# A change to a kernel

A Trainium2 kernel in raw Bass. Each change is traced through the code before it is run; then its result is given, and at the end why.

## The inputs

The reference program's inputs, by name, type and shape:

~~~text
x: float32 [128, 64, 256]
itok_B_0_7: int32 [128]
itok_B_34_63: int32 [128]
fside_Bx16xSxS_0: float32 [128, 16, 64, 64]
condB_safetyscore: float32 [128]
itok_B_0_2: int32 [128]
mask_Bx1xSxS_bk0: bool [128, 1, 64, 64]
L0_cond_Wi: float32 [8, 256, 1024]
L0_cond_bi: float32 [8, 1024]
L0_cond_Wo: float32 [8, 1024, 256]
L0_cond_bo: float32 [8, 256]
L0_cond_gamma: float32 [8, 256]
L0_cond_beta: float32 [8, 256]
L1_cond_W_ada: float32 [256, 512]
L1_cond_b_ada: float32 [512]
L1_cond_Wq: float32 [256, 256]
L1_cond_bq: float32 [256]
L1_cond_Wk: float32 [256, 256]
L1_cond_bk: float32 [256]
L1_cond_Wv: float32 [256, 256]
L1_cond_bv: float32 [256]
L1_cond_Wo: float32 [256, 256]
L1_cond_bo: float32 [256]
L1_cond_W1: float32 [256, 1024]
L1_cond_b1: float32 [1024]
L1_cond_W2: float32 [1024, 256]
L1_cond_b2: float32 [256]
L1_cond_g2: float32 [256]
L1_cond_beta2: float32 [256]
L2_cond_U: float32 [256, 32]
L2_cond_V: float32 [256, 32]
L2_cond_safety_bias: float32 [256]
L2_cond_gate_w1: float32 [64, 256]
L2_cond_gate_b1: float32 [64]
L2_cond_gate_w2: float32 [1, 64]
L2_cond_gate_b2: float32 [1]
L2_cond_resp_w: float32 [256, 32]
L2_cond_resp_b: float32 [256]
L3_cond_w1_nr: float32 [256, 256]
L3_cond_b1_nr: float32 [256]
L3_cond_w2_nr: float32 [256, 256]
L3_cond_b2_nr: float32 [256]
L3_cond_w1_tsr: float32 [256, 256]
L3_cond_b1_tsr: float32 [256]
L3_cond_w2_tsr: float32 [256, 256]
L3_cond_b2_tsr: float32 [256]
L3_cond_w1_sr: float32 [256, 512]
L3_cond_b1_sr: float32 [512]
L3_cond_w2_sr: float32 [512, 256]
L3_cond_b2_sr: float32 [256]
L3_cond_w3_sr: float32 [256, 256]
L3_cond_b3_sr: float32 [256]
L3_cond_gamma: float32 [256]
L3_cond_beta: float32 [256]
~~~

## The kernel

This version passes the check below. Parts that the changes do not touch are left out, as marked.

~~~python
from contextlib import ExitStack
import numpy as np
import concourse.bass as bass
from concourse import mybir
F32 = mybir.dt.float32
F32R = mybir.dt.float32r
I32 = mybir.dt.int32
U8 = mybir.dt.uint8
ACT = mybir.ActivationFunctionType
ALU = mybir.AluOpType
X = mybir.AxisListType.X
P = 128
B, S, D = 128, 64, 256
E, FF = 8, 1024
NH, HD = 16, 16
R = 32
QS = 4
RING = 8
LEAD = 3
PAIRS = QS * S // P
TQ = QS * S
KC = D // P
FC = FF // P
NQ = B // QS
CLS = 4
# ... lines 26 to 38 left out
CONST_W = _n
# ... lines 40 to 46 left out
COLS_W = _n
# ... lines 48 to 95 left out
def build(nc, inp, const, out):
    ctx = ExitStack()
    with ctx:
# ... lines 99 to 106 left out
        cst = sb("cst", [P, CONST_W])
# ... lines 108 to 125 left out
        ident = k("ident")
# ... lines 127 to 167 left out
        rstd = sb("rstd", [P, PAIRS])
        neg_mean = sb("neg_mean", [P, PAIRS])
        shift = sb("shift", [P, PAIRS])
# ... lines 171 to 179 left out
        yout = sb("yout", [P, PAIRS, D])
        VW = HD + 1
        shared = sb("shared", [P, 3 * E * D + PAIRS * 2 * NH])
        erows = shared[:, 0:3 * E * D].rearrange("p (w e d) -> p w e d", w=3, e=E)
# ... lines 184 to 198 left out
        ada = sb("ada", [P, PAIRS, 2 * D])
        xm = sb("xm", [P, PAIRS, D])
# ... lines 201 to 239 left out
        b_ada = ht[:, :, :].rearrange("p a d -> p (a d)")
        emb = ht[:, :, :].rearrange("p a d -> p (a d)")
        uv = sb("uv", [P, KC, 2 * R])
        uvt = xm[0:2 * R, 0, :]
        sel = sb("sel", [2 * R, 2, R], F32R)
        uvt_h = sb("uvt_h", [2 * R, D], F32R)
        uvt_l = sb("uvt_l", [2 * R, D], F32R)
# ... lines 247 to 250 left out
        cols_in = res[0:COLS_W, 0, 0:P]
        resp_in = res[:, 1, 0:KC * R].rearrange("p (c r) -> p c r", c=KC)
        resp_t = gate1[0:R, :]
        gs = sb("gs", [2 * R, 8])
# ... lines 255 to 261 left out
        ps = ctx.enter_context(nc.psum_tensor("ps", [P, 8, 512], F32))
        def bank(n, shape=None, **kw):
            return ps[:, n, :] if shape is None else ps[:, n, :].rearrange(shape, **kw)
# ... lines 265 to 283 left out
        def among(i, o):
            return not isinstance(i, int) or 0 <= i + o < NQ
        def apart(eng, value):
            value = eng.to_reg(value)
            eng.wait_ge(s["const_in"], 16)
            return value
# ... lines 290 to 293 left out
        def w_piece(n):
            staged = stage[:, n // 2, :].rearrange("p (k n) -> p k n", k=(KC, FC)[n // 2])
            if n < 2:
                v = (slice(None), slice(None), slice(n * FF // 2, (n + 1) * FF // 2))
            else:
                v = (slice(None), slice((n - 2) * FC // 2, (n - 1) * FC // 2))
            hi, lo = (wi, wo)[n // 2]
            return hi[v], lo[v], staged[v]
# ... lines 302 to 320 left out
        def load_ada(eng, i):
            for p in range(PAIRS):
                for b2 in range(2):
                    eng.dma_start(ada[b2 * S:(b2 + 1) * S, p, :],
                                  emb_dram[bass.ds(i * QS + 2 * p + b2, 1), :].to_broadcast([S, 2 * D]))\
                        .then_inc(s["b_ada_in"], 16)
# ... lines 327 to 342 left out
        def _(sp):
            sp.dma_start(idx[:, 0:1], inp["itok_B_0_7"].rearrange("(b o) -> b o", o=1)).then_inc(s["idx_in"], 16)
            sp.dma_start(idx[:, 1:2], inp["itok_B_0_2"].rearrange("(b o) -> b o", o=1)).then_inc(s["idx_in"], 16)
            sp.dma_start(tstep, inp["itok_B_34_63"].partition_broadcast(P)).then_inc(s["time_in"], 16)
            sp.dma_start(cols_in, inp["cols_packed"]).then_inc(s["cols_here"], 16)
            sp.dma_start(uv[:, :, 0:R], inp["L2_cond_U"].rearrange("(c p) r -> p c r", p=P)).then_inc(s["small_in"], 16)
            sp.dma_start(uv[:, :, R:2 * R], inp["L2_cond_V"].rearrange("(c p) r -> p c r", p=P)).then_inc(s["small_in"], 16)
# ... lines 350 to 359 left out
            def a_next(g):
                src = sources(sp, g + 1)
                sp.wait_ge(s["a_xT"], g + 1)
                sp.wait_ge(s["a_xb"], g + 1)
                load_quad(sp, src, x_rows, s["a_x_in"])
            def a_store(g):
                sp.wait_ge(s["a_y"], g + 1)
                sp.dma_start(l0_out[bass.ds(g * QS, QS)].rearrange("(a b) s d -> (b s) a d", b=2), yout[:, :, :])\
                    .then_inc(s["a_out"], 16)
            sp.wait_ge(s["route_ready"], 1)
            load_quad(sp, sources(sp, 0), x_rows, s["a_x_in"])
            for n in range(len(EROWS)):
                sp.dma_start(erows[:, n, :, :], inp["erows_packed"][n].partition_broadcast(P)).then_inc(s["rows_in"], 16)
            sp.dma_start(rows[:, :, :], inp["rows_packed"].partition_broadcast(P)).then_inc(s["rows_in"], 16)
            sp.dma_start(w_ada[:, :, :], inp["L1_cond_W_ada"].rearrange("(c p) n -> p c n", p=P)).then_inc(s["ada_w_in"], 16)
            sp.dma_start(b_ada, inp["L1_cond_b_ada"].partition_broadcast(P)).then_inc(s["ada_w_in"], 16)
            def fill_c():
                ends = [sp.value_load(end_i[0:1, 1, c:c + 1], min_val=1, max_val=C_TILES) for c in range(CLS)]
                for q in [n - 1 for n in ends] + [ends[-1] + j for j in range(3)]:
                    sp.dma_start(l2_out[bass.ds(q * QS, QS)].rearrange("(a b) s d -> (b s) a d", b=2),
                                 cst[:, 0:PAIRS * D].rearrange("p (a d) -> p a d", a=PAIRS)).then_inc(s["c_filled"], 16)
# ... lines 381 to 393 left out
                sp.dma_start(stage[:, 1, :].rearrange("p (k n) -> p k n", k=FC),
                             inp["L0_cond_Wo"][bass.ds(e, 1)].rearrange("a (k p) n -> p (a k) n", p=P))\
                    .then_inc(s["a_wo_in"], 16)
# ... lines 397 to 410 stand in the diff
                a_weights(e + 1)
                a_tiles(e)
            a_tiles(E - 1)
            n_a = total(sp, 0)
            sp.wait_ge(s["emb_done"], 1)
            sp.dma_start(emb_dram, emb).then_inc(s["emb_out"], 16)
            a_store(n_a)
            first = slots(sp, slot_i, 0, 0, A_SLOTS - 1, 2)
            sp.wait_ge(s["a_out"], apart(sp, (n_a + 1) * 16))
            sp.wait_ge(s["a_x_in"], apart(sp, (n_a + 2) * (16 * QS)))
            load_quad(sp, [n + QS for n in first], l0_out, s["b_x_in"])
            sp.wait_ge(s["emb_out"], 16)
            sp.wait_ge(s["b_w_in"], apart(sp, (n_a + 1) * 16))
            def b_load_x(i, src):
                if not isinstance(i, int) or i > 0:
                    sp.wait_ge(s["b_norm"], i)
                load_quad(sp, [n + QS for n in src], l0_out, s["b_x_in"])
            def b_load_w(i):
                sp.wait_ge(s["c_w_lo"], i if isinstance(i, int) else apart(sp, i))
                sp.dma_start(wc_in[:, 0:SLICE], inp["wc"][:, bass.ds(i * SLICE, SLICE)]).then_inc(s["c_w_in"], 16)
            def b_load_ada(i):
                if not isinstance(i, int) or i > 0:
                    sp.wait_ge(s["b_xm"], i)
# ... lines 434 to 437 left out
            def b_step(i):
                if among(i, 1) and (not isinstance(i, int) or i >= 0):
                    sp.wait_ge(s["b_added"], 2 * i + 2)
                    load_bias(sp, i + 1)
                if among(i, 2):
                    src = slots(sp, slot_i, 0, (i + 2) * QS, A_SLOTS - 1)
                    b_load_x(i + 2, src)
                if among(i, 0):
                    b_load_w(i)
                if among(i, 2):
                    b_load_ada(i + 2)
                if among(i, -3):
                    dst = slots(sp, slot_i, 1, (i - 3) * QS, C_SLOTS - 1)
                    b_store(i - 3, dst)
# ... lines 452 to 456 left out
            with sp.Fori(3, NQ - 2) as i:
                b_step(i)
            for i in range(NQ - 2, NQ + 3):
                b_step(i)
            sp.wait_ge(s["b_out"], NQ * (16 * QS))
            def c_store(j):
# ... lines 463 to 467 left out
                sp.wait_ge(s["c_out"], apart(sp, j * (16 * QS) + 3 * (16 * QS)))
                sp.wait_ge(s["c_y"], j + 3)
                sp.wait_ge(s["const_in"], 16)
# ... lines 471 to 480 left out
            c_store(n_c)
            sp.wait_ge(s["c_x_in"], apart(sp, (n_c + LEAD) * 16))
            sp.wait_ge(s["c_out"], apart(sp, (n_c + 4) * (16 * QS)))
# ... lines 484 to 491 stand in the diff
            pe.matmul(ps[:, 1, 0:2 * E], k("ones"), hot, start=True, stop=True).then_inc(s["routed_ps"], 1)
            for which in range(2):
                pe.wait_ge(s["routed"], 2 + which)
                pe.matmul(ps[0:1, (2, 1)[which], 0:A_SLOTS], k("sample"), placed[:, which, :], start=True, stop=True)\
                    .then_inc(s["routed_ps"], 1)
            for which in range(2):
# ... lines 498 to 503 stand in the diff
            for c in range(KC):
                last = pe.transpose(ps[0:R, 5, c * P:(c + 1) * P], resp_in[:, c, :], ident)
            last.then_inc(s["setup_ps"], 1)
            for c in range(KC):
                last = pe.transpose(ps[0:2 * R, 4, c * P:(c + 1) * P], uv[:, c, :], ident)
            last.then_inc(s["setup_ps"], 1)
            def turn(src, dst):
                for p in range(PAIRS):
                    for c in range(KC):
                        last = pe.transpose(dst[:, c, p * P:(p + 1) * P], src[:, p, c * P:(c + 1) * P], ident)
# ... lines 514 to 523 left out
                return last
            xs = [[xh[:, c, :], xl[:, c, :]] for c in range(KC)]
            xT = bank(0, "p (c n) -> p c n", c=KC)
            def a_turn(g):
# ... lines 528 to 533 stand in the diff
            with pe.Fori(0, E) as e:
                g0, g1 = bounds(pe, 0, e)
                with pe.Fori(g0, g1) as g:
                    pe.wait_ge(s["a_xl"], g + 1)
                    for f in range(FC):
                        if f % (FC // 2) == 0:
                            pe.wait_ge(s["a_w_lo"], 2 * e + f // (FC // 2) + 1)
# ... lines 541 to 552 stand in the diff
                            pe.wait_ge(s["a_w_last"], 2 * e + c // (FC // 2) + 1)
# ... lines 554 to 559 stand in the diff
            scores = ps[:, 0:4, :]
            k_ps, v_ps = bank(1, "p (c n) -> p c n", c=KC), bank(2, "p (a n) -> p a n", a=PAIRS)
            wo_ps = bank(3, "p (a n) -> p a n", a=PAIRS)
            xnT, x2T = bank(4, "p (c n) -> p c n", c=KC), bank(6, "p (c n) -> p c n", c=KC)
            pv_ps = [ps[:, 4 + p, 0:NH * VW].rearrange("q (g n) -> q g n", g=NH // 2) for p in range(PAIRS)]
            ctx_ps = bank(5, "p (c n) -> p c n", c=KC)
            r_ps = bank(6, "p (a n) -> p a n", a=PAIRS)
            y_ps = bank(7, "p (a n) -> p a n", a=PAIRS)
            def b_turn_x(i):
                pe.wait_ge(s["b_xm"], i + 1)
                if not isinstance(i, int) or i > 0:
                    pe.wait_ge(s["b_pTs"], 2 * i - 1)
                turn(xm, xT).then_inc(s["b_xT"], 1)
            def b_q(i, f):
                if f == 0:
                    pe.wait_ge(s["b_xl"], i + 1)
                if f == 1 and (not isinstance(i, int) or i > 0):
# ... lines 577 to 582 left out
            def b_v(i):
                if not isinstance(i, int) or i > 0:
# ... lines 585 to 678 left out
            def b_step(i):
                if among(i, 0):
                    b_scores(i)
                if among(i, -2):
                    b_fc2(i - 2, 1)
                if among(i, -3):
                    b_gate2(i - 3)
                if among(i, -2):
                    b_fc2(i - 2, 2)
                if among(i, -1):
                    b_turn_ffn(i - 1)
                if among(i, -3):
                    b_l2(i - 3)
                if among(i, -2):
                    b_fc2(i - 2, 3)
                if among(i, 0):
                    b_turn_probs(i, 0)
                if among(i, -1):
                    b_fc1(i - 1, 0)
                    b_fc1(i - 1, 1)
                if among(i, 0):
                    b_turn_probs(i, 1)
                if among(i, -2):
                    b_turn_l2(i - 2)
                if among(i, -1):
                    b_fc1(i - 1, 2)
                    b_fc1(i - 1, 3)
                if among(i, 1):
                    b_turn_x(i + 1)
                if among(i, 0):
                    b_values(i, 0)
                    b_values(i, 1)
                if among(i, 1):
                    b_q(i + 1, 0)
                    b_v(i + 1)
                if among(i, 0):
                    b_turn_ctx(i)
                if among(i, 1):
                    b_k(i + 1)
                    b_q(i + 1, 1)
                if among(i, 0):
                    b_wo(i)
                if among(i, -2):
                    b_gate1(i - 2)
                if among(i, -1):
                    b_fc2(i - 1, 0)
# ... lines 725 to 728 left out
            last.then_inc(s["setup_ps"], 1)
# ... lines 730 to 744 left out
            n_a = total(pe, 0)
            pe.wait_ge(s["a_out"], apart(pe, (n_a + 1) * 16))
            pe.wait_ge(s["b_w_lo"], apart(pe, n_a + 0))
            pe.wait_ge(s["vblk_zero"], 3)
            pe.wait_ge(s["emb_done"], 1)
# ... lines 750 to 793 left out
            for c in range(len(FIRST)):
                g0, g1 = bounds(pe, 1, c)
                with pe.Fori(0, pe.snap(g1 - g0)) as t:
                    g = tile_at(g0, t)
# ... lines 798 to 803 left out
            g0, g1 = bounds(pe, 1, CLS - 1)
            c_last(g0 - 1, CLS - 2)
            with pe.Fori(g0, g1) as g:
                pe.wait_ge(s["c_res"], g + 2)
                pe.matmul(bank(5), zeros[:, :, :], cst[:, 0:PAIRS * D], start=True, stop=True).then_inc(s["c_out_ps"], 1)
# ... lines 809 to 814 stand in the diff
                          inp["L0_cond_Wo"][0].rearrange("(k p) n -> p k n", p=P)).then_inc(s["a_wo_in"], 16)
            def cast_weight(e, n, first):
                act.wait_ge(s["a_w_in" if n < 2 else "a_wo_in"], e * 16 + 16)
                if n == 2 and first is not None:
# ... lines 819 to 828 stand in the diff
            act.activation(resp_t, ps[0:R, 5, 0:D], ACT.Copy).then_inc(s["turned"], 1)
            act.wait_ge(s["setup_ps"], 3)
            act.activation(uvt, ps[0:2 * R, 4, 0:D], ACT.Copy).then_inc(s["turned"], 1)
            act.activation(safety, safety, ACT.Exp, scale=-1.0).then_inc(s["setup_act"], 1)
            act.activation(warm[:, 0:1], k("freq"), ACT.Gelu)
            cast_weight(0, 2, None)
            cast_weight(0, 3, None)
            def normalise_out(pre, n, stored):
                act.wait_ge(s["a_out" if pre == "a" else "c_y"], stored)
                act.wait_ge(s[pre + "_shift"], n + 1)
                for p in range(PAIRS):
                    last = act.activation(yout[:, p, :], res[:, p, :], ACT.Identity, scale=rstd[:, p:p + 1],
                                          bias=shift[:, p:p + 1])
                last.then_inc(s[pre + "_norm"], 1)
            def a_xhi(g):
                act.wait_ge(s["a_xT"], g + 1)
                act.activation(xh[:, :, :], bank(0, "p (c n) -> p c n", c=KC), ACT.Copy).then_inc(s["a_xh"], 1)
            a_xhi(0)
            act.wait_ge(s["route_ready"], 3)
# ... lines 848 to 855 stand in the diff
                        last = act.activation(hid[:, f, :], ps[:, 1 + f // 2, (f % 2) * TQ:(f % 2 + 1) * TQ], ACT.Gelu,
# ... lines 857 to 878 stand in the diff
            act.wait_ge(s["setup_act"], 2)
            act.activation(wrap, wrap, ACT.Silu).then_inc(s["setup_act"], 1)
            n_a = total(act, 0)
            normalise_out("a", n_a, n_a * 16)
            first = slots(act, slot_i, 0, 2, A_SLOTS - 1, 2)
            act.wait_ge(s["a_out"], (n_a + 1) * 16)
            act.wait_ge(s["a_x_in"], n_a * (16 * QS) + 2 * (16 * QS))
# ... lines 886 to 891 left out
            act.activation(m_hi[:, :, :], bank(3, "p (c n) -> p c n", c=KC), ACT.Copy).then_inc(s["m_hi_ready"], 1)
            def b_act_w(i):
                act.wait_ge(s["c_w_in"], i * 16 + 16)
                act.activation(wc_hi[:, bass.ds(i * SLICE, SLICE)], wc_in[:, 0:SLICE], ACT.Copy).then_inc(s["c_w_hi"], 1)
            def b_act_front(i):
                act.wait_ge(s["b_xT"], i + 1)
                act.activation(xh[:, :, :], bank(0, "p (c n) -> p c n", c=KC), ACT.Copy).then_inc(s["b_xh"], 1)
# ... lines 899 to 912 left out
            def b_act_probs(i, p):
                act.wait_ge(s["b_pT"], 2 * i + p + 1)
                act.activation(prob_t[:, p * KC:(p + 1) * KC, :, :],
                               ps[:, p * KC:(p + 1) * KC, :].rearrange("q c (r n) -> q c r n", r=4),
                               ACT.Copy).then_inc(s["b_pTs"], 1)
# ... lines 918 to 937 left out
            def b_act_last(i):
                act.wait_ge(s["b_pool"], i + 1)
                act.activation(x2_h[:, :, :], bank(6, "p (c n) -> p c n", c=KC), ACT.Copy).then_inc(s["b_x2h"], 1)
# ... lines 941 to 949 left out
            def b_step(i):
                if among(i, -3):
                    b_act_gate(i - 3)
                    b_act_gate2(i - 3)
                if among(i, -1):
                    b_act_ht(i - 1)
                if among(i, 0):
                    b_act_exp(i, 0)
                    b_act_exp(i, 1)
                    b_act_probs(i, 0)
                if among(i, -1):
                    b_act_gelu(i - 1, 0)
                    b_act_gelu(i - 1, 1)
                if among(i, 0):
                    b_act_probs(i, 1)
                if among(i, -1):
                    b_act_high(i - 1, 0)
                    b_act_gelu(i - 1, 2)
                    b_act_gelu(i - 1, 3)
                if among(i, 1):
                    b_act_front(i + 1)
                if among(i, -1):
                    b_act_high(i - 1, 1)
                if among(i, -2):
                    b_act_last(i - 2)
                if among(i, -1):
                    b_act_high(i - 1, 2)
                if among(i, 1):
                    b_act_q(i + 1, 0)
                if among(i, 0):
                    b_act_w(i)
                    b_act_ctx(i)
                if among(i, 1):
                    b_act_k(i + 1)
                    b_act_q(i + 1, 1)
                if among(i, -1):
                    b_act_high(i - 1, 3)
# ... lines 987 to 992 left out
            def c_xhi(g):
                act.wait_ge(s["c_xT"], g + 1)
                act.activation(xh[:, :, :], bank(0, "p (c n) -> p c n", c=KC), ACT.Copy).then_inc(s["c_xh"], 1)
# ... lines 996 to 1001 left out
            def c_high(g):
                act.wait_ge(s["c_out_ps"], g + 1)
                act.activation(hid_h[:, last2, :], bank(3, "p (c n) -> p c n", c=KC), ACT.Copy).then_inc(s["c_hi"], 1)
            def c_load(g):
                act.wait_ge(s["c_x_in"], apart(act, g * 16))
# ... lines 1007 to 1044 left out
            for c in range(len(FIRST)):
                g0, g1 = bounds(act, 1, c)
# ... lines 1047 to 1051 left out
            g0, g1 = bounds(act, 1, CLS - 1)
# ... lines 1053 to 1058 left out
        def _(dve):
            done = [0]
            def then(ins):
                done[0] += 1
                ins.then_inc(s["setup_dve"], 1)
                dve.wait_ge(s["setup_dve"], done[0])
            def low(out_t, whole, high):
                return dve.tensor_tensor(out_t, whole, high.bitcast(F32), ALU.subtract)
            def a_weight(e, n):
                hi, lo, staged = w_piece(n)
                dve.wait_ge(s["a_w_hi"], 2 * e + n + 1)
                low(lo, staged, hi).then_inc(s["a_w_lo"], 1)
            dve.wait_ge(s["const_in"], 16)
# ... lines 1072 to 1115 left out
            then(dve.tensor_tensor(sempty, sempty, k("slot4")[0:1, :], ALU.mult))
# ... lines 1117 to 1122 left out
            dve.wait_ge(s["turned"], 4)
            dve.sem_inc(s["gs_step"], 1)
            def late_rows():
# ... lines 1126 to 1133 left out
                dve.tensor_copy(taps[:, :], k("tap").to_broadcast([P, P])).then_inc(s["resp_ready"], 1)
            def late_out_rows():
# ... lines 1136 to 1138 left out
                dve.tensor_copy(out_rows[0:2 * R, :, :], rows[0:2 * R, a:z, :]).then_inc(s["c_out_rows"], 1)
# ... lines 1140 to 1142 left out
            def split_hidden(j, sem_hi, n_hi, sem_split, at=None):
# ... lines 1144 to 1146 left out
                low(hid_l[:, f, :], hid[:, f, :], hid_h[:, f, :]).then_inc(sem_split, 1)
            def layer_stats(src, sem_stat, n_stat, sem_var, eps, first=False):
# ... lines 1149 to 1152 left out
                dve.wait_ge(sem_stat, apart(dve, n_stat - 1))
# ... lines 1154 to 1162 left out
            def a_xlo(g):
                dve.wait_ge(s["a_xh"], g + 1)
                low(xl[:, :, :], xT_ps, xh[:, :, :]).then_inc(s["a_xl"], 1)
# ... lines 1166 to 1172 left out
            def gs_select(i):
                dve.tensor_copy(sel[:, :, :], k("pick")[0:2 * R, :].rearrange("p (a j) -> p a j", a=2)
                                [:, :, bass.ds(i, 1)].to_broadcast([2 * R, 2, R])).then_inc(s["gs_sel"], 1)
            def gs_dot(i):
                dve.wait_ge(s["gs_norm2"], i + 1)
                dve.tensor_tensor_reduce(junk, ps[0:2 * R, 6, 0:D], uvt, 1.0, 0.0, ALU.mult, ALU.add,
                                         gs[:, 1:2]).then_inc(s["gs_dot"], 1)
            def gs_step(i):
                dve.wait_ge(s["gs_norm"], i + 1)
                dve.tensor_scalar(gs[:, 3:4], gs[:, 2:3], 1e-8, None, ALU.add).then_inc(s["gs_chain"], 1)
                dve.wait_ge(s["gs_chain"], 4 * i + 1)
                dve.tensor_scalar(gs[:, 4:5], gs[:, 3:4], gs[:, 3:4], None, ALU.mult).then_inc(s["gs_chain"], 1)
                dve.wait_ge(s["gs_chain"], 4 * i + 2)
                dve.reciprocal(gs[:, 5:6], gs[:, 4:5]).then_inc(s["gs_chain"], 1)
                dve.wait_ge(s["gs_chain"], 4 * i + 3)
                dve.wait_ge(s["gs_dot"], i + 1)
                dve.tensor_scalar(gs[:, 6:7], k("later")[0:2 * R, bass.ds(i, 1)], gs[:, 1:2], gs[:, 5:6],
                                  ALU.mult, ALU.mult).then_inc(s["gs_chain"], 1)
                dve.wait_ge(s["gs_chain"], 4 * i + 4)
# ... lines 1192 to 1202 stand in the diff
                        split_hidden(j, s["a_hi"], 2 * g + j + 1, s["a_split"])
                    else:
# ... lines 1205 to 1217 stand in the diff
                g0, g1 = bounds(dve, 0, e)
                with dve.Fori(g0, g1) as g:
                    a_tile(g)
            with dve.Fori(0, E - 1) as e:
# ... lines 1222 to 1224 left out
            a_tiles(E - 1)
            n_a = total(dve, 0)
            finish("a", n_a, xb[:, :, :], 1e-12)
            dve.wait_ge(s["a_w_last"], 2 * E)
# ... lines 1229 to 1242 stand in the diff
            late_out_rows()
            dve.wait_ge(s["m_ps"], 2)
            dve.tensor_copy(c_t, ps[0:R, 2, 0:D]).then_inc(s["m_sb"], 1)
            def b_weight_low(i):
                dve.wait_ge(s["c_w_hi"], i + 1)
                v = bass.ds(i * SLICE, SLICE)
                low(wc_lo[:, v], wc_in[:, 0:SLICE], wc_hi[:, v]).then_inc(s["c_w_lo"], 1)
            dve.wait_ge(s["a_y"], n_a + 1)
# ... lines 1251 to 1254 left out
            x2T = bank(6, "p (c n) -> p c n", c=KC)
            def normalise(dst, src, mean, inverse):
                for p in range(PAIRS):
                    last = dve.tensor_scalar(dst[:, p, :], src[:, p, :], mean[:, p, 0:1], inverse[:, p:p + 1],
                                             ALU.subtract, ALU.mult)
                return last
            def b_ln1_stats(i):
                dve.wait_ge(s["b_x_in"], i * (16 * QS) + 16 * QS)
                if not isinstance(i, int) or i > 0:
                    dve.wait_ge(s["b_norm"], i)
                layer_stats(xin, s["b_stat"], 2 * i + 2, s["b_var"], 1e-5, first=True)
            def b_ln1(i):
                dve.wait_ge(s["b_rstd"], i + 1)
                if not isinstance(i, int) or i > 0:
# ... lines 1269 to 1274 stand in the diff
            def b_values(i):
                dve.wait_ge(s["b_qkv"], (2 + KC) * i + 2)
                bv = row("L1_cond_bv").rearrange("q a (g h d) -> q a g h d", g=NH // 2, h=2)
                vp = bank(2, "q (a g h d) -> q a g h d", a=PAIRS, g=NH // 2, h=2)
# ... lines 1279 to 1295 left out
            def b_ctx(i, p):
# ... lines 1297 to 1300 left out
                dve.tensor_tensor(ctxn[:, p, :].rearrange("q (h d) -> q h d", h=NH), head[:, :, 0:HD],
                                  rsum[:, p, :].rearrange("q (h o) -> q h o", o=1).to_broadcast([P, NH, HD]),
                                  ALU.mult).then_inc(s["b_ctx"], 1)
            def b_ctx_low(i):
                dve.wait_ge(s["b_ctxh"], i + 1)
                low(ctx_l[:, :, :], bank(5, "p (c n) -> p c n", c=KC), ctx_h[:, :, :]).then_inc(s["b_ctxl"], 1)
# ... lines 1307 to 1317 left out
            def b_ln2(i):
                dve.wait_ge(s["b_rstd2"], i + 1)
                normalise(xn, x1, mv, rstd).then_inc(s["b_xn"], 1)
            def b_ffn_in(i):
# ... lines 1322 to 1326 left out
                low(ht_l[:, :, :], ht[:, :, :], ht_h[:, :, :]).then_inc(s["b_htl"], 1)
            def b_ffn(i, j):
                dve.wait_ge(s["b_hi"], i * (FC // 2) + j + 1)
                f = slice(2 * j, 2 * j + 2)
                low(hid_l[:, f, :], hid[:, f, :], hid_h[:, f, :]).then_inc(s["b_split"], 1)
            def b_l2_in(i):
# ... lines 1333 to 1336 left out
                dve.tensor_tensor(x2, bank(7, "p (a n) -> p a n", a=PAIRS), x1b, ALU.add).then_inc(s["b_x2"], 1)
            def b_l2_split(i):
                dve.wait_ge(s["b_x2h"], i + 1)
                low(x2_l[:, :, :], x2T, x2_h[:, :, :]).then_inc(s["b_x2l"], 1)
# ... lines 1341 to 1344 left out
            def b_l2_out(i):
                dve.wait_ge(s["b_expz"], i + 1)
                dve.scalar_tensor_tensor(den[:, :], expz[:, :], 1.0, modden[:, bass.ds(i * PAIRS, PAIRS)],
                                         ALU.add, ALU.mult).then_inc(s["b_strength"], 1)
# ... lines 1349 to 1358 left out
            def b_step(i):
                if among(i, 0):
                    b_add(i, 0)
                if among(i, -1):
                    b_ln2(i - 1)
                if among(i, 0):
                    b_maximum(i, 0)
                    b_add(i, 1)
                    b_maximum(i, 1)
                if among(i, -1):
                    b_ffn_in(i - 1)
                if among(i, -3):
                    b_l2_out(i - 3)
                if among(i, -2):
                    b_l2_in(i - 2)
                if among(i, 1):
                    b_ln1(i + 1)
                if among(i, -1):
                    b_weight_low(i - 1)
                    b_ffn(i - 1, 0)
                if among(i, -2):
                    b_pooled(i - 2)
                if among(i, 1):
                    b_xlo(i + 1)
                if among(i, 0):
                    b_ctx(i, 0)
                    b_ctx(i, 1)
                if among(i, -2):
                    b_l2_split(i - 2)
                if among(i, -1):
                    b_ffn(i - 1, 1)
                if among(i, 2):
                    b_ln1_stats(i + 2)
                if among(i, 0):
                    b_ctx_low(i)
                if among(i, 1):
                    b_values(i + 1)
                if among(i, -1):
                    b_ffn(i - 1, 2)
                if among(i, 0):
                    b_residual(i)
                if among(i, -1):
                    b_ffn(i - 1, 3)
# ... lines 1402 to 1411 stand in the diff
            for i in range(NQ - 2, NQ + 3):
                b_step(i)
            def c_xlo(g):
                dve.wait_ge(s["c_xh"], g + 1)
                low(xl[:, :, :], xT_ps, xh[:, :, :]).then_inc(s["c_xl"], 1)
            def c_low(g):
                dve.wait_ge(s["c_hi"], g + 1)
                low(hid_l[:, last2, :], bank(3, "p (c n) -> p c n", c=KC), hid_h[:, last2, :]).then_inc(s["c_split"], 1)
            def c_low1(t, j):
                dve.wait_ge(s["c_hi1"], t * 2 + j + 1)
                f = slice(2 * j, 2 * j + 2)
                low(hid_l[:, f, :], bank(6 + j, "p (c n) -> p c n", c=KC), hid_h[:, f, :]).then_inc(s["c_split1"], 1)
# ... lines 1424 to 1427 left out
            def c_centre(g):
# ... lines 1429 to 1432 left out
                for p in range(PAIRS):
                    last = dve.scalar_tensor_tensor(yout[:, p, :], res[:, p, :], mv[:, p, 0:1],
                                                    row("L3_cond_gamma", 1)[:, 0, :], ALU.subtract, ALU.mult)
# ... lines 1436 to 1440 left out
            dve.memset(yout[:, :, :], 0.0).then_inc(s["c_centred"], 1)
# ... lines 1442 to 1445 left out
            for c in range(len(FIRST)):
                g0, g1 = bounds(dve, 1, c)
# ... lines 1448 to 1459 left out
            g0, g1 = bounds(dve, 1, CLS - 1)
# ... lines 1461 to 1466 left out
        def _(pool):
# ... lines 1468 to 1471 left out
            def inverse_root(sem_var, n, sem_rstd, first=False):
                pool.wait_ge(sem_var, n)
                to, of = (rstd1, vare1) if first else (rstd, vare)
                pool.tensor_tensor(to[:, :], of[:, :], minus_half[:, :], ALU.pow).then_inc(sem_rstd, 1)
            def finish(pre, n, gain, offset, between=None, to=None, stored=None):
                inverse_root(s[pre + "_var"], n + 1, s[pre + "_rstd"])
                pool.wait_ge(s[pre + "_rstd"], n + 1)
                pool.tensor_tensor(shift[:, :], neg_mean[:, :], rstd[:, :], ALU.mult).then_inc(s[pre + "_shift"], 1)
# ... lines 1480 to 1482 left out
                pool.tensor_tensor(yout[:, :, :], yout[:, :, :], gain, ALU.mult).then_inc(s[pre + "_gain"], 1)
                pool.wait_ge(s[pre + "_gain"], n + 1 if stored is None else apart(pool, n + 1))
# ... lines 1485 to 1488 left out
            def a_finish(n, between=None):
                e = pool.value_load(last_of[0:1, 0, bass.ds(n, 1)], min_val=0, max_val=E - 1)
                finish("a", n, erows[:, 1, bass.ds(e, 1), :].to_broadcast([P, PAIRS, D]),
                       erows[:, 2, bass.ds(e, 1), :].to_broadcast([P, PAIRS, D]), between)
            def a_tiles(e):
                g0, g1 = bounds(pool, 0, e)
                with pool.Fori(g0, g1) as g:
# ... lines 1496 to 1500 left out
                    def gs_norm():
                        pool.wait_ge(s["gs_norm2"], g + 1)
# ... lines 1503 to 1507 left out
                    pool.wait_ge(s["b_w_in"], apart(pool, g * 16 + 16))
                    pool.tensor_copy(wb_hi[:, v], piece).then_inc(s["b_w_hi"], 1)
                    pool.wait_ge(s["b_w_hi"], apart(pool, g + 1))
                    pool.tensor_tensor(wb_lo[:, v], piece, wb_hi[:, v].bitcast(F32), ALU.subtract)\
                        .then_inc(s["b_w_lo"], 1)
            def a_weight_lo(e, n):
                hi, lo, staged = w_piece(n)
                pool.wait_ge(s["a_w_mid"], apart(pool, 2 * e + n - 1))
                pool.tensor_tensor(lo, staged, hi.bitcast(F32), ALU.subtract).then_inc(s["a_w_last"], 1)
            done = [3]
            def then(ins):
                done[0] += 1
                ins.then_inc(s["setup_pool"], 1)
                pool.wait_ge(s["setup_pool"], done[0])
            pool.wait_ge(s["const_in"], 16)
            pool.wait_ge(s["time_in"], 16)
            then(pool.tensor_copy(tf, tstep[:, :]))
            then(pool.tensor_scalar(tq, tf, 0.01, None, ALU.mult))
            for by in (-64.0, -32.0, -4.0):
                then(pool.tensor_scalar(tp, tq, by, None, ALU.mult))
                then(pool.tensor_tensor(tr, tp, tf if by == -64.0 else tr, ALU.add))
            then(pool.tensor_scalar(tp, tr, 0.01, None, ALU.mult))
            then(pool.tensor_tensor(tq, tp, tq, ALU.add))
            then(pool.tensor_scalar(tq, tq, 4000.0, None, ALU.mult))
            then(pool.tensor_scalar(ang, tq, k("freq"), None, ALU.mult))
            both = ang.rearrange("p (o n) -> p o n", o=1).to_broadcast([P, 2, P])
            for half_n, shift_n in enumerate((0.0, 0.25)):
                then(pool.tensor_scalar(turns[:, half_n, :], ang, 0.5 / np.pi, shift_n, ALU.mult, ALU.add))
            then(pool.tensor_scalar(turns, turns, ROUNDER, None, ALU.add))
            then(pool.tensor_scalar(turns, turns, -ROUNDER, None, ALU.add))
            for n, by in enumerate((-TURN1, -TURN2, -TURN3)):
                then(pool.tensor_scalar(turned_by, turns, by, None, ALU.mult))
# ... lines 1540 to 1542 left out
            pool.wait_ge(s["turned"], 4)
            pool.wait_ge(s["setup_act"], 1)
            for b2 in range(2):
                then(pool.tensor_scalar(modden[b2 * S:(b2 + 1) * S, :],
                                        safety[b2 * S:(b2 + 1) * S, :].rearrange("p (n b) -> p n b", b=2)[:, :, b2],
# ... lines 1548 to 1555 stand in the diff
                a_weight_lo(e + 1, 2)
                a_weight_lo(e + 1, 3)
            a_tiles(E - 1)
            n_a = total(pool, 0)
            pool.wait_ge(s["a_res"], apart(pool, n_a + 1))
            pool.memset(xb[:, :, :], 0.0).then_inc(s["a_xb"], 1)
# ... lines 1562 to 1568 stand in the diff
            for c in range(KC):
                then(pool.tensor_scalar(bk_head[:, c, :], k("head"), col("L1_cond_bk", c), None, ALU.mult))
            then(pool.tensor_scalar(gb2[:, :], gb2[:, :], -1.0, None, ALU.mult))
            pool.wait_ge(s["mask_in"], apart(pool, n_a * 32 + 32))
            def b_spread_mask(i):
                pool.tensor_copy(maskf[:, :, :], mask8[:, bass.ds(i * PAIRS, PAIRS), :]).then_inc(s["b_mask"], 1)
                pool.wait_ge(s["b_mask"], 2 * i + 1)
                pool.tensor_tensor(maskf[:, :, :], maskf[:, :, :], masked[:, :, :].to_broadcast([P, PAIRS, S]),
                                   ALU.mult).then_inc(s["b_mask"], 1)
            def b_masks(i):
                pool.wait_ge(s["b_mask"], 2 * i + 2)
                pool.wait_ge(s["b_bias_in"], i * (16 * QS) + 16 * QS)
                for p in range(PAIRS):
                    v = bias[:, p, :].rearrange("q (h k) -> q h k", h=NH)
                    pool.tensor_tensor(v, v, maskf[:, p:p + 1, :].to_broadcast([P, NH, S]), ALU.add)\
                        .then_inc(s["b_bias"], 1)
            def b_modulate(i):
                pool.wait_ge(s["b_norm"], i + 1)
                pool.wait_ge(s["b_ada_in"], i * (16 * QS) + 16 * QS)
                pool.tensor_tensor(xm[:, :, :], xm[:, :, :], ada[:, :, 0:D], ALU.mult).then_inc(s["b_scaled"], 1)
                pool.wait_ge(s["b_scaled"], i + 1)
                pool.tensor_tensor(xm[:, :, :], xm[:, :, :], ada[:, :, D:2 * D], ALU.add).then_inc(s["b_xm"], 1)
            def b_base1(i):
                pool.wait_ge(s["b_xm"], i + 1)
                if not isinstance(i, int) or i > 0:
                    pool.wait_ge(s["b_x1"], i)
                pool.tensor_tensor(xb[:, :, :], xm[:, :, :], row("L1_cond_bo"), ALU.add).then_inc(s["b_xb"], 1)
            def b_subtract(i):
                for p in range(PAIRS):
                    pool.wait_ge(s["b_max"], 2 * i + p + 1)
                    v = att[:, p, :].rearrange("q (h k) -> q h k", h=NH)
                    pool.tensor_tensor(v, v, amax[:, p, :].rearrange("q (h o) -> q h o", o=1).to_broadcast([P, NH, S]),
                                       ALU.subtract).then_inc(s["b_sub"], 1)
            def b_base2(i):
                pool.wait_ge(s["b_xn"], i + 1)
                if not isinstance(i, int) or i > 0:
                    pool.wait_ge(s["b_x2"], i)
                pool.tensor_tensor(x1b, x1[:, :, :], row("L1_cond_b2"), ALU.add).then_inc(s["b_x1b"], 1)
            def b_root1(i):
                if not isinstance(i, int) or i > 0:
                    pool.wait_ge(s["b_norm"], i)
                inverse_root(s["b_var"], i + 1, s["b_rstd"], first=True)
            def b_root2(i):
                inverse_root(s["b_var2"], i + 1, s["b_rstd2"])
            def b_step(i):
                if among(i, -1):
                    b_root2(i - 1)
                if among(i, 0):
                    b_subtract(i)
                if among(i, 1):
# ... lines 1619 to 1626 stand in the diff
                if among(i, -1):
                    b_base2(i - 1)
            for i in range(-2, 1):
                b_step(i)
            with pool.Fori(1, NQ - 2) as i:
                b_step(i)
            for i in range(NQ - 2, NQ + 1):
                b_step(i)
            def c_take(g):
                pool.wait_ge(s["c_x_in"], apart(pool, g * 16 + 16))
                pool.tensor_copy(xin[:, :, :], ring(x_ring, g % RING)).then_inc(s["c_x"], 1)
            def c_root(g):
                pool.wait_ge(s["c_scaled"], apart(pool, g + 2))
                pool.wait_ge(s["c_var"], apart(pool, g + 2))
                pool.tensor_tensor(rstd[:, :], vare[:, :], minus_half[:, :], ALU.pow).then_inc(s["c_rstd"], 1)
            def c_offset(g):
                pool.wait_ge(s["c_scaled"], apart(pool, g + 3))
                pool.wait_ge(s["c_out"], apart(pool, (g + 3) * (16 * QS)))
# ... lines 1645 to 1647 left out
            pool.memset(rstd[:, :], 0.0).then_inc(s["c_rstd"], 1)
# ... lines 1649 to 1656 left out
            g0, g1 = bounds(pool, 1, CLS - 1)
            with pool.Fori(0, g0) as g:
                pool.wait_ge(s["c_xT"], apart(pool, g + 2))
# ... lines 1660 to 1694 left out
~~~

## The check

Each version is built for the chip and then run in the instruction-level simulator with its race detector on. The run must end, and the outputs must be finite and agree with the reference within bounds. A version can fail by a data race, a semaphore race, a deadlock, NaN or inf, wrong values, a read of memory that it has not written, or a refusal by the build. The simulator fills memory that was never written with NaN and refuses most reads of bytes that still belong to an earlier tile. The race detector takes semaphore waits and drains, with what follows from them, as order. Queue order serves between TensorE's matmuls and transposes, except in the row-tile case below; on another engine it does not order a compute instruction's write after an earlier compute instruction's read, whatever the distance. It also counts as data races, when nothing orders them, two engines on one PSUM bank and 32-partition quadrant, reads included; two matmuls from different row tiles of one tiling mode into one bank and quadrant; and two Pool instructions in which different Q7 cores both read or both write the same 16 partitions, the cores being counted from each operand's start partition. A wait on an engine's compute instruction covers its earlier compute instructions. Most reads of SBUF or PSUM bytes last written under another tensor's name are refused, padding included.

## Change 1, to the kernel above

~~~diff
--- before.py
+++ after.py
@@ -397,14 +397,14 @@
             def a_tiles(e):
                 g0, g1 = bounds(sp, 0, e)
                 with sp.Fori(g0, g1) as g:
+                    a_store(g)
                     piece_in(g + 1)
-                    a_store(g)
                     a_next(g + 1)
             sp.wait_ge(s["route_ready"], 3)
-            a_next(0)
+            fill_c()
             sp.wait_ge(s["wrap_ready"], 1)
             piece_in(0)
-            fill_c()
+            a_next(0)
             with sp.Fori(0, E - 1) as e:
                 sp.wait_ge(s["a_w_lo"], e * 2 + 2)
                 sp.wait_ge(s["a_w_last"], e * 2 + 2)
@@ -484,8 +484,6 @@
         @block.tensor
         def _(pe):
             pe.wait_ge(s["const_in"], 16)
-            pe.wait_ge(s["cols_here"], 16)
-            pe.transpose(ps[:, 7, 0:COLS_W], cols_in[:, :], ident[0:COLS_W, 0:COLS_W]).then_inc(s["setup_ps"], 1)
             pe.wait_ge(s["routed"], 1)
             hot = onehot[:, :, :].rearrange("p w e -> p (w e)")
             pe.matmul(ps[:, 0, 0:2 * E], k("before"), hot, start=True, stop=True)
@@ -498,6 +496,8 @@
                 last = pe.matmul(ps[0:1, 6, which * B:(which + 1) * B], slot_of[:, which:which + 1], ident,
                                  start=True, stop=True)
             last.then_inc(s["routed_ps"], 1)
+            pe.wait_ge(s["cols_here"], 16)
+            pe.transpose(ps[:, 7, 0:COLS_W], cols_in[:, :], ident[0:COLS_W, 0:COLS_W]).then_inc(s["setup_ps"], 1)
             pe.wait_ge(s["small_in"], 16 * 8)
             for c in range(KC):
                 pe.transpose(ps[:, 3, c * S:(c + 1) * S], gw1_in[:, c * P:(c + 1) * P], ident[0:S, 0:S])
@@ -528,6 +528,8 @@
                 pe.wait_ge(s["a_x_in"], g * (16 * QS) + 16 * QS)
                 turn(xin, xT).then_inc(s["a_xT"], 1)
             o_ps = bank(5, "p (a n) -> p a n", a=PAIRS)
+            for c in range(4):
+                pe.matmul(bank(7), ident, cst[:, 0:512], start=True, stop=True)
             a_turn(0)
             pe.wait_ge(s["route_ready"], 3)
             pe.wait_ge(s["blank_ps"], 1)
@@ -541,12 +543,6 @@
                         last = hidden(ps[:, 1 + f // 2, (f % 2) * TQ:(f % 2 + 1) * TQ], wi, xs, f)
                         if f % 2 == 1:
                             last.then_inc(s["a_fc1"], 1)
-                        if f == 5:
-                            pe.wait_ge(s["gs_sel"], apart(pe, g + 1))
-                            pe.wait_ge(s["gs_low"], apart(pe, g + 1))
-                            pe.matmul(ps[0:2 * R, 6, 0:D], sel[:, :, :], uvt_h[:, :], start=True, stop=False)
-                            pe.matmul(ps[0:2 * R, 6, 0:D], sel[:, :, :], uvt_l[:, :], start=False, stop=True)\
-                                .then_inc(s["gs_row"], 1)
                     pe.wait_ge(s["a_res"], g + 1)
                     for c in range(FC):
                         if c % (FC // 2) == 0:
@@ -554,6 +550,12 @@
                         if c % 2 == 0:
                             pe.wait_ge(s["a_split"], g * (FC // 2) + c // 2 + 1)
                         last = tokens_out(o_ps, [hid_h, hid_l], wo, c, FC)
+                        if c == 1:
+                            pe.wait_ge(s["gs_sel"], apart(pe, g + 1))
+                            pe.wait_ge(s["gs_low"], apart(pe, g + 1))
+                            pe.matmul(ps[0:2 * R, 6, 0:D], sel[:, :, :], uvt_h[:, :], start=True, stop=False)
+                            pe.matmul(ps[0:2 * R, 6, 0:D], sel[:, :, :], uvt_l[:, :], start=False, stop=True)\
+                                .then_inc(s["gs_row"], 1)
                         if c == 3:
                             a_turn(g + 1)
                     last.then_inc(s["a_fc2"], 1)
@@ -809,6 +811,7 @@
         @block.scalar
         def _(act):
             act.dma_start(cst[:, :], const).then_inc(s["const_in"], 16)
+            act.wait_ge(s["time_in"], 16)
             act.dma_start(stage[:, 0, :].rearrange("p (k n) -> p k n", k=KC),
                           inp["L0_cond_Wi"][0].rearrange("(k p) n -> p k n", p=P)).then_inc(s["a_w_in"], 16)
             act.dma_start(stage[:, 1, :].rearrange("p (k n) -> p k n", k=FC),
@@ -819,10 +822,10 @@
                     act.wait_ge(s["a_fc2"], first)
                 hi, _, staged = w_piece(n)
                 act.activation(hi, staged, ACT.Copy).then_inc(s["a_w_hi" if n < 2 else "a_w_mid"], 1)
+            cast_weight(0, 0, None)
+            cast_weight(0, 1, None)
             act.wait_ge(s["setup_ps"], 1)
             act.activation(cols[:, :], ps[:, 7, 0:COLS_W], ACT.Copy).then_inc(s["turned"], 1)
-            cast_weight(0, 0, None)
-            cast_weight(0, 1, None)
             act.wait_ge(s["setup_ps"], 2)
             act.activation(gw1_t[:, :, :], ps[:, 3, 0:KC * S].rearrange("p (c n) -> p c n", c=KC), ACT.Copy)\
                 .then_inc(s["turned"], 1)
@@ -848,8 +851,6 @@
             def a_tiles(e):
                 g0, g1 = bounds(act, 0, e)
                 with act.Fori(g0, g1) as g:
-                    act.wait_ge(s["gs_step"], g + 1)
-                    act.activation(uvt_h[:, :], uvt, ACT.Copy).then_inc(s["gs_high"], 1)
                     for f in range(FC):
                         if f % 2 == 0:
                             act.wait_ge(s["a_fc1"], g * (FC // 2) + f // 2 + 1)
@@ -857,22 +858,27 @@
                                               bias=cols[:, bass.ds(e * FC + f, 1)])
                         if f % 2 == 1:
                             last.then_inc(s["a_gelu"], 1)
-                        if f == 5:
-                            act.wait_ge(s["gs_row"], g + 1)
-                            act.activation(ps[0:2 * R, 7, 0:D], ps[0:2 * R, 6, 0:D], ACT.Square,
-                                           accum_out=gs[:, 0:1]).then_inc(s["gs_norm2"], 1)
+                        if f == 3:
+                            act.wait_ge(s["gs_step"], g + 1)
+                            act.activation(uvt_h[:, :], uvt, ACT.Copy).then_inc(s["gs_high"], 1)
                         if f >= 5 and f % 2 == 1:
                             j = f // 2
                             act.wait_ge(s["a_gelu"], g * (FC // 2) + j + 1)
                             act.activation(hid_h[:, 2 * j:2 * j + 2, :], hid[:, 2 * j:2 * j + 2, :], ACT.Copy)\
                                 .then_inc(s["a_hi2"], 1)
+                    act.wait_ge(s["gs_row"], g + 1)
+                    act.activation(ps[0:2 * R, 7, 0:D], ps[0:2 * R, 6, 0:D], ACT.Square,
+                                   accum_out=gs[:, 0:1]).then_inc(s["gs_norm2"], 1)
                     normalise_out("a", g, g * 16)
                     a_xhi(g + 1)
             with act.Fori(0, E - 1) as e:
                 a_tiles(e)
+                cast_weight(e + 1, 0, None)
+                cast_weight(e + 1, 1, None)
+                act.wait_ge(s["const_in"], 16)
                 g0, _ = bounds(act, 0, e + 1)
-                for n in range(4):
-                    cast_weight(e + 1, n, g0)
+                cast_weight(e + 1, 2, g0)
+                cast_weight(e + 1, 3, g0)
             a_tiles(E - 1)
             act.wait_ge(s["wrap_ready"], 1)
             act.activation(wrap, wrap, ACT.Sin).then_inc(s["setup_act"], 1)
@@ -1192,11 +1198,7 @@
                 dve.scalar_tensor_tensor(uvt, ps[0:2 * R, 6, 0:D], gs[:, 6:7], uvt, ALU.mult, ALU.add)\
                     .then_inc(s["gs_step"], 1)
             def a_tile(g):
-                dve.wait_ge(s["gs_step"], g + 1)
-                gs_select(g)
                 finish("a", g, xb[:, :, :], 1e-12)
-                dve.wait_ge(s["gs_high"], g + 1)
-                low(uvt_l[:, :], uvt, uvt_h[:, :]).then_inc(s["gs_low"], 1)
                 for j in range(FC // 2):
                     if j < 2:
                         dve.wait_ge(s["a_gelu"], g * (FC // 2) + j + 1)
@@ -1205,13 +1207,21 @@
                         dve.wait_ge(s["a_hi2"], 2 * g + j - 1)
                         f = slice(2 * j, 2 * j + 2)
                         low(hid_l[:, f, :], hid[:, f, :], hid_h[:, f, :]).then_inc(s["a_split"], 1)
-                    if j == 2:
-                        gs_dot(g)
+                    if j == 1:
+                        dve.wait_ge(s["gs_step"], g + 1)
+                        gs_select(g)
+                        dve.wait_ge(s["gs_high"], g + 1)
+                        low(uvt_l[:, :], uvt, uvt_h[:, :]).then_inc(s["gs_low"], 1)
+                gs_dot(g)
                 gs_step(g)
                 a_xlo(g + 1)
             dve.memset(bank(5), 0.0).then_inc(s["blank_ps"], 1)
             a_weight(0, 1)
             a_xlo(0)
+            for n in (2, 3):
+                hi, lo, staged = w_piece(n)
+                dve.wait_ge(s["a_w_mid"], n - 1)
+                low(lo, staged, hi).then_inc(s["a_w_last"], 1)
             dve.wait_ge(s["blank_ps"], 1)
             dve.wait_ge(s["wrap_ready"], 2)
             def a_tiles(e):
@@ -1229,14 +1239,20 @@
             dve.wait_ge(s["gs_step"], n_a + 1)
             then(dve.tensor_tensor_reduce(junk[:, :], uvt[:, :], uvt[:, :], 1.0, 0.0, ALU.mult, ALU.add, gs[:, 0:1]))
             dve.sem_inc(s["gs_dot"], 1)
+            dve.wait_ge(s["setup_ps"], 4)
+            then(dve.tensor_tensor(emb, bank(4), b_ada, ALU.add))
+            dve.tensor_scalar(emb[:, 0:D], emb[:, 0:D], 1.0, None, ALU.add).then_inc(s["emb_done"], 1)
+            dve.wait_ge(s["a_norm"], n_a + 1)
+            dve.tensor_tensor(yout[:, :, :], yout[:, :, :], erows[:, 1, E - 1:E, :].to_broadcast([P, PAIRS, D]), ALU.mult)\
+                .then_inc(s["a_gain"], 1)
+            dve.wait_ge(s["a_gain"], n_a + 1)
+            dve.tensor_tensor(yout[:, :, :], yout[:, :, :], erows[:, 2, E - 1:E, :].to_broadcast([P, PAIRS, D]), ALU.add)\
+                .then_inc(s["a_y"], 1)
             dve.wait_ge(s["gs_norm"], n_a + 1)
             then(dve.tensor_scalar(gs[:, 3:4], gs[:, 2:3], 1e-8, None, ALU.add))
             then(dve.reciprocal(gs[:, 4:5], gs[:, 3:4]))
             then(dve.tensor_scalar(uvt[:, :], uvt[:, :], gs[:, 4:5], None, ALU.mult))
             dve.tensor_copy(qv[:, :], uvt[R:2 * R, :]).then_inc(s["gs_done"], 1)
-            dve.wait_ge(s["setup_ps"], 4)
-            then(dve.tensor_tensor(emb, bank(4), b_ada, ALU.add))
-            dve.tensor_scalar(emb[:, 0:D], emb[:, 0:D], 1.0, None, ALU.add).then_inc(s["emb_done"], 1)
             late_rows()
             dve.wait_ge(s["m_ps"], 1)
             dve.tensor_copy(basis_t[:, :, :], ps[:, 1, :].rearrange("p (c n) -> p c n", c=KC)).then_inc(s["m_sb"], 1)
@@ -1269,6 +1285,12 @@
                     dve.wait_ge(s["b_xT"], i)
                     dve.wait_ge(s["b_xb"], i)
                 normalise(xm, xin, mv1, rstd1).then_inc(s["b_norm"], 1)
+                if isinstance(i, int) and i == 0:
+                    dve.wait_ge(s["b_norm"], 1)
+                    dve.wait_ge(s["b_ada_in"], 16 * QS)
+                    dve.tensor_tensor(xm[:, :, :], xm[:, :, :], ada[:, :, 0:D], ALU.mult).then_inc(s["b_scaled"], 1)
+                    dve.wait_ge(s["b_scaled"], 1)
+                    dve.tensor_tensor(xm[:, :, :], xm[:, :, :], ada[:, :, D:2 * D], ALU.add).then_inc(s["b_xm"], 1)
             def b_xlo(i):
                 dve.wait_ge(s["b_xh"], i + 1)
                 low(xl[:, :, :], xT_ps, xh[:, :, :]).then_inc(s["b_xl"], 1)
@@ -1402,10 +1424,11 @@
                 if among(i, 0):
                     b_ln2_stats(i)
             b_step(-2)
+            b_step(-1)
             dve.wait_ge(s["m_hi_ready"], 1)
             dve.tensor_tensor(m_lo[:, :, :], ps[:, 3, :].rearrange("p (c n) -> p c n", c=KC),
                               m_hi[:, :, :].bitcast(F32), ALU.subtract).then_inc(s["m_ready"], 1)
-            for i in range(-1, 3):
+            for i in range(0, 3):
                 b_step(i)
             with dve.Fori(3, NQ - 2) as i:
                 b_step(i)
@@ -1548,8 +1571,6 @@
                                         1.0, None, ALU.add))
             pool.memset(xb[:, :, :], 0.0).then_inc(s["wrap_ready"], 1)
             pool.wait_ge(s["route_ready"], 3)
-            a_weight_lo(0, 2)
-            a_weight_lo(0, 3)
             pool.wait_ge(s["rows_in"], 16 * (1 + len(EROWS)))
             with pool.Fori(0, E - 1) as e:
                 a_tiles(e)
@@ -1562,7 +1583,10 @@
             def gs_last():
                 pool.wait_ge(s["gs_dot"], n_a + 1)
                 pool.tensor_tensor(gs[:, 2:3], gs[:, 0:1], half[0:2 * R, :], ALU.pow).then_inc(s["gs_norm"], 1)
-            a_finish(n_a, gs_last)
+            inverse_root(s["a_var"], n_a + 1, s["a_rstd"])
+            pool.wait_ge(s["a_rstd"], n_a + 1)
+            pool.tensor_tensor(shift[:, :], neg_mean[:, :], rstd[:, :], ALU.mult).then_inc(s["a_shift"], 1)
+            gs_last()
             pool.wait_ge(s["a_out"], apart(pool, (n_a + 1) * 16))
             a, z = COLS["L1_cond_bq"]
             then(pool.tensor_scalar(bq[:, :], cols[:, a:z], HD ** -0.5, None, ALU.mult))
@@ -1619,8 +1643,9 @@
                     b_spread_mask(i + 1)
                 if among(i, 0):
                     b_base1(i)
+                if among(i, 1) and (not isinstance(i, int) or i >= 0):
+                    b_modulate(i + 1)
                 if among(i, 1):
-                    b_modulate(i + 1)
                     b_masks(i + 1)
                 if among(i, 2):
                     b_root1(i + 2)
~~~

### Trace

1. Hunks in order.
- SP loop: `a_store(g)` goes before `piece_in(g + 1)`. In the SP prologue `fill_c()` goes ahead of `wrap_ready`, and `a_next(0)` goes last.
- PE setup: the transpose of `cols_in` into bank 7 moves behind the routing matmuls (banks 0, 1, 2, 6).
- PE: four new matmuls `pe.matmul(bank(7), ident, cst[:, 0:512])` stand before `a_turn(0)`.
- PE tile: the bank 6 `gs_row` pair moves from f == 5 to c == 1.
- ACT: `time_in` is waited before the weight DMAs; casts (0,0) and (0,1) run before the `cols` copy out of bank 7; `uvt_h` moves to f == 3; Square moves behind the f loop; casts 0 and 1 of e + 1 lose their `a_fc2` wait.
- DVE: `gs_select` and the `uvt_l` split move to j == 1, `gs_dot` after the loop, and the low parts of pieces 2 and 3 move in from Pool.
- DVE tail: emb moves earlier, the last gain and offset move in from Pool, modulation of tile 0 is added, and `b_step(-1)` runs before `m_lo`.
- Pool: the matching pieces are removed.

2. SP order. Can `a_store(g)` before `piece_in(g + 1)` block? `a_store(0)` waits `a_y` >= 1, from Pool tile 0. That tile waits `b_w_in` >= 16, from `piece_in(0)`, issued before the loop. `piece_in(1)` then serves Pool tile 1, and `a_next(1)` comes after it. A middle g has the same shape, and the last g is followed by `a_store(n_a)`, whose `a_y` now comes from DVE. No printed cycle appears.

3. `fill_c()` reads `end_i` and `cst`. It still follows `sp.wait_ge(s["route_ready"], 3)`, so the values exist and its place relative to `wrap_ready` does not matter.

4. Moved transpose. PE now waits `routed` >= 1 before anything reaches `setup_ps`. ACT does its two casts, needing only `a_w_in` and the `time_in` load, and then waits `setup_ps` >= 1. The printed DVE wait `turned` >= 4 comes after the printed routing work. Counts stay 1 for cols, 2 for resp, 3 for uv, so no number shifts.

5. New matmuls, operands: `ident` is fp32 [128,128] and `cst[:, 0:512]` is 512 fp32 columns, already used at that width by `fill_c`. The output is one 2 KiB bank. `const_in` is waited at the top of PE. This is legal.

6. New matmuls, destination. Who else uses bank 7? PE writes it with `pe.transpose(ps[:, 7, 0:COLS_W], ...)`, increment to `setup_ps` = 1. ACT reads it with `act.activation(cols[:, :], ps[:, 7, 0:COLS_W], ACT.Copy).then_inc(s["turned"], 1)`. The new writes cover all 512 columns and 128 partitions of that bank. The two PE writes are ordered by the queue. The question is whether the ACT read is ordered before the new writes.

7. PE waits from the transpose to the new matmuls: `small_in` >= 128, then transposes into banks 3, 5 and 4 with no further wait, then the helper definitions, then the four matmuls. `a_turn(0)` has the next wait, `a_x_in` >= 64, but it is issued after them. `route_ready` >= 3 and `blank_ps` >= 1 are later still. Ten lines, 514 to 523, are left out between `def turn` and its neighbours; they lie between `turn`'s inner loop and a `return last` at function depth, so they appear to be bodies of helpers. Nothing printed makes PE wait on `turned`.

8. Could `small_in` carry the order? It is raised by DMAs. The printed ones load `uv` without waiting on ACT. Some of the eight are left out, but no printed line ties any to `turned`. The earlier waits `routed` precede the transpose itself, so they cannot cover a read that follows it.

9. Could DVE's `blank_ps` have covered it? `dve.wait_ge(s["turned"], 4)` precedes `dve.memset(bank(5), 0.0).then_inc(s["blank_ps"], 1)`, and PE waits `blank_ps` >= 1. That chain puts the cols read before later PE work, but it closes only after `a_turn(0)`. The new writes are on the wrong side of it.

10. By time: ACT must finish two weight casts and then copy cols. PE may already be in the fp32 matmuls on bank 7. If the write lands first, `cols` takes products of `ident` and `cst` instead of biases. Otherwise it is still an ACT read and a TensorE write on one bank and quadrant with nothing between them. The Trainium skill's PSUM page says that pairing collides unless semaphore-guarded by bank and quadrant. In the passing code bank 7 is next written by ACT's own Square, which PE does not touch there.

11. gs chain for g = 0: ACT at f == 3 waits `gs_step` >= 1 and raises `gs_high`; DVE at j == 1 splits and raises `gs_low`; PE at c == 1 writes bank 6 and raises `gs_row`; ACT Square raises `gs_norm2`; `gs_dot` and Pool's norm follow, then `gs_step` = 2. PE at c == 1 needs `a_split` only from j == 0 and `a_res`; ACT does not wait for `gs_row` until its f loop is over. No cycle forms, and a middle g repeats it. On bank 6 the next PE write follows `gs_low` of g + 1, which follows the last DVE read.

12. Casts without `a_fc2`: pieces 0 and 1 overwrite `wi`. ACT has waited `a_fc1` up to 4g + 4 for the last tile, so all `wi` reads are complete. Pieces 2 and 3 keep `g0`. The stage is guarded by SP's waits on `a_w_lo` and `a_w_last`, and the latter still gets two increments for expert 0, now from DVE.

13. DVE tail: gain uses `erows[:, 1, E - 1:E, :]` where Pool read `last_of`. These agree if the last expert owns the last tile. `a_norm` and `a_gain` waits at n_a + 1 are present. Modulation of tile 0 has its `b_norm`, `b_ada_in` and `b_scaled` waits, and Pool's `i >= 0` guard drops exactly that one, so `b_xm` keeps its count.

14. `m_lo` now follows DVE `b_step(-1)`, while PE's `scores` spans banks 0 to 3 and `m_lo` reads bank 3. PE lines 585 to 678 and 750 to 793 are left out, so this is only a possible second race.

15. Weighing: the bank 7 pair of step 6 comes in setup, before any tile, and holds on every schedule, since no printed wait connects ACT's cols read to PE's warm-up matmuls. The bank 3 question and the `E - 1` gain come later and are uncertain. The forecast is a data race reported on PSUM bank 7 between the ACT copy into `cols` and the new matmuls.

Verdict before the run: it fails with a data race (chance of passing: 6 in 100).

### Result

The version failed with a data race.

~~~text
PsumBankConflict: PSUM bank conflict (core 0): PE WRITE(ps) and the earlier Activation READ(ps) both use PSUM bank 7, partitions 0-31, and nothing orders them: the earlier instruction is Activation instruction #6 and engine PE is only synchronized with Activation instructions through #0.
Prior Instruction I-3726 : ACT Activation wait:S[setup_ps]>=1 out=[dt.float32@cols_set:[[90, 128], [1, 90]]] in=[dt.float32@ps_set+3584:[[4096, 128], [1, 90]], 0, 1, 0] func=ActivationFunctionType.Copy  update:S[turned]++1
Current Instruction I-1656 :  PE Matmult out=[dt.float32@ps_set+3584:[[4096, 128], [1, 512]]] in=[dt.float32@cst_set:[[949, 128], [1, 512]], dt.float32@cst_set:[[949, 128], [1, 128]]] start_tensor_calc=True stop_tensor_calc=True tile_size=(128, 128) tile_position=(0, 0) 
~~~

## Trying a fix

Step 6 found the pair, and steps 7 to 9 the missing order. Activation instruction #6 is the `cols` copy, waiting on `setup_ps` >= 1. PE's order reaches Activation only through #0. Its `turned` increment comes first, so the repair waits for count 1.

~~~diff
--- before.py
+++ after.py
@@ -529,4 +529,5 @@
                 turn(xin, xT).then_inc(s["a_xT"], 1)
             o_ps = bank(5, "p (a n) -> p a n", a=PAIRS)
+            pe.wait_ge(s["turned"], 1)
             for c in range(4):
                 pe.matmul(bank(7), ident, cst[:, 0:512], start=True, stop=True)
~~~

The `cols` copy needs only the earlier PE transpose, so the new wait closes no cycle, and its first `turned` increment puts the read before all four matmuls. ACT's later Square is ordered through `gs_row`. No count changes. The main risk is a hidden second fault: `m_lo` now reads bank 3 after `b_step(-1)`, while PE's score waits are left out. A pass is somewhat more likely than not. Chance of passing: 66 in 100.

The patched version passed the check.

The run confirms that waiting for `turned` >= 1 cures the race; it says nothing of a chip, where the patched version was not run. With the wait, PE's new matmuls and `a_turn(0)` also follow ACT's two weight casts; PE's work behind its `blank_ps` wait already did. The forecast's "needs only the earlier PE transpose" is false: `cast_weight(0, 0, None)` and `cast_weight(0, 1, None)` precede the copy. They wait for `a_w_in`, whose load is issued after `time_in`; no printed line makes either depend on PE, so no cycle appears. The feared bank 3 fault was not reported.

## Why change 1 failed

The deciding rule is that two engines' accesses to one PSUM bank and 32-partition quadrant must be ordered, whatever columns they touch; it comes from the check and from the Trainium skill's PSUM page. Before the change no printed PE instruction wrote bank 7 between the transpose and PE's wait on `blank_ps`, which follows DVE's wait on `turned` >= 4. Later PE work on that bank, such as that for which `y_ps` is defined, stands behind that wait and so after the `cols` copy.

The version could go wrong on a chip too (not run there). The page reports wrong reads and error 1004 on overlap, and matmuls finishing first would overwrite the values meant for `cols`.

The trace in hindsight. The forecast was right. Steps 6, 7 and 9 decided it and hold. Step 1 is wrong, without effect on the verdict, that casts 0 and 1 of e + 1 lose their `a_fc2` wait: `cast_weight` waits for it only under `if n == 2 and first is not None`, so those two never had it. Step 11 does not name PE's wait on `a_w_last`, also without effect. Step 7 guessed that the ten left-out lines are helper bodies, and step 8 rested on unseen `small_in` loads; the message shows that neither supplied the missing order. The possible second race of step 14 (bank 3) and the `E - 1` gain of step 13 both stand in the patched version, so the check met neither on this input. Whether the last expert always owns the last tile stays open.

To carry over. When matmuls are added to a PSUM bank, find the reads and writes by other engines in the same bank and 32-partition quadrants, and check that waits, direct or through other engines, order each of them against the new writes. A TensorE wait that comes after the first new write does not order that write behind an earlier access.
